# A change to a kernel

A Trainium2 kernel in raw Bass. Each change is traced through the code before it is run; then its result is given, and at the end why.

## The inputs

The reference program's inputs, by name, type and shape:

~~~text
x: float32 [6250, 64]
src: int32 [206250]
dst: int32 [206250]
edge_attr_32: float32 [206250, 32]
L0_gnn_W1: float32 [160, 64]
L0_gnn_b1: float32 [64]
L0_gnn_W2: float32 [64, 64]
L0_gnn_b2: float32 [64]
L0_gnn_Wa1: float32 [160, 64]
L0_gnn_ba1: float32 [64]
L0_gnn_Wa2: float32 [64, 1]
L0_gnn_ba2: float32 [1]
L0_gnn_Wu1: float32 [128, 64]
L0_gnn_bu1: float32 [64]
L0_gnn_Wu2: float32 [64, 64]
L0_gnn_bu2: float32 [64]
~~~

## The kernel

This version passes the check below. Parts that the changes do not touch are left out, as marked.

~~~python
import concourse.bass as bass
from concourse import mybir
# ... lines 3 to 16 stand in the diff
    H2 = 2 * U
    U1 = U + 1
    TG = EDGE_TILES
    GE = TG * P
    NG = -(-C // GE)
    LAST = NG - 1
    TQ = 4
# ... lines 24 to 30 stand in the diff
    NBT = 4
    NB = NT // NBT
    NPAIR = (NT + 1) // 2
    UT = 8
    UB = NT // UT
    RING = 6
# ... lines 37 to 43 stand in the diff
    p_tab = nc.dram_tensor("p_tab", (N, H2), F32).ap()
    q_tab = nc.dram_tensor("q_tab", (N, H2), F32).ap()
    ctx = ExitStack()
    with ctx:
        def sb(name, shape, dt=F32):
            return ctx.enter_context(nc.sbuf_tensor(name, shape, dt))
        def sem(name):
            return ctx.enter_context(nc.semaphore(name))
        def flat(t):
            return t[:].rearrange("p a b -> p (a b)")
        ident = sb("ident", [P, P])
        iota = sb("iota", [P, P])
        row_no = sb("row_no", [P, 1])
        ones = sb("ones", [P, P])
        tile0 = sb("tile0", [P, NT])
        mask = sb("mask", [P, TL])
# ... lines 60 to 65 stand in the diff
        wu1d = sb("wu1d", [P, P])
        wu1a = sb("wu1a", [U, U])
        wu2d = sb("wu2d", [P, P])
        bu1c = sb("bu1c", [P, 1])
        bu2b = sb("bu2b", [P, D])
# ... lines 71 to 82 stand in the diff
        wsum = sb("wsum", [P, 2])
        zp = sb("zp", [P, 1])
# ... lines 85 to 87 left out
        bad1 = sb("bad1", [1, 4])
        flag = sb("flag", [1, 1], I32)
# ... lines 90 to 102 stand in the diff
        lgb = sb("lgb", [P, 4 * TG])
        qmax = sb("qmax", [32, 1])
# ... lines 105 to 113 left out
        zall = sb("zall", [P, 1])
# ... lines 115 to 142 stand in the diff
        (base_ok, baseB_done, baseB_ok, var_ok, hn_ok, hT_done, h_ok, p_done, p_act, p_dve, q_done, q_ok) = (
            sem(n) for n in ("base_ok", "baseB_done", "baseB_ok", "var_ok", "hn_ok", "hT_done", "h_ok",
                             "p_done", "p_act", "p_dve", "q_done", "q_ok"))
        row_st = [sem(f"row_st{i}") for i in range(RING)]
        ef_ld = [sem("ef_ld0"), sem("ef_ld1")]
        src_ld = [sem("src_ld0"), sem("src_ld1")]
# ... lines 149 to 155 stand in the diff
        (w_ok, wm_ok, v_ok, part_done, acc_ok, ref_ok) = (
            sem(n) for n in ("w_ok", "wm_ok", "v_ok", "part_done", "acc_ok", "ref_ok"))
        (bad_ok, misfit_ok, flag_ok) = (sem(n) for n in ("bad_ok", "misfit_ok", "flag_ok"))
        (ws_ok, zp_ok, refx_ok, scaled_ok, zall_done, zall_ok, rz_ok) = (
            sem(n) for n in ("ws_ok", "zp_ok", "refx_ok", "scaled_ok", "zall_done", "zall_ok", "rz_ok"))
# ... lines 161 to 170 left out
        def wait(eng, s, n):
            if not (isinstance(n, int) and n <= 0):
                eng.wait_ge(s, n)
# ... lines 174 to 180 left out
        def rows_of(b):
            return P if b < UB else U
# ... lines 183 to 191 left out
        def is_last(g):
            return isinstance(g, int) and g == LAST
        def following(g):
# ... lines 195 to 215 stand in the diff
        out_t = out[0:(NT - 1) * P, :].rearrange("(t p) d -> p t d", p=P)
# ... lines 217 to 219 left out
        def _(sp):
            for h in (0, 2):
                t0, t1 = PIECES[h][0], min(PIECES[h][1], NT - 1)
# ... lines 223 to 238 stand in the diff
            sp.dma_start(w2e[U:U1, :], b2[None, :]).then_inc(w_ld2, 16)
            for j in range(2):
                half = slice(j * D, (j + 1) * D)
                sp.dma_start(bu1c[half, :], bu1[:, None]).then_inc(w_ld2, 16)
            sp.dma_start(b_q[:, 0:U], b1[None, :].broadcast_to([P, U])).then_inc(w_ld2, 16)
# ... lines 244 to 250 stand in the diff
                sp.dma_start(wu2d[half, half], Wu2).then_inc(w_ld2, 16)
            def store_rows(tab, tab_t, b, i):
                if b < NB:
                    sp.dma_start(tab_t[:, b * NBT:(b + 1) * NBT, :], rows[:, i % RING, :, :]).then_inc(row_st[i % RING], 16)
                else:
                    sp.dma_start(tab[(NT - 1) * P:N, :], rows[0:LT, i % RING, 0, :]).then_inc(row_st[i % RING], 16)
            for b in range(NB + 1):
# ... lines 258 to 283 stand in the diff
                if b < UB:
                    sp.dma_start(out_t[:, b * UT:(b + 1) * UT, :], y[:, b % 2, :, :]).then_inc(out_st[b % 2], 16)
# ... lines 286 to 290 left out
        def _(pool):
# ... lines 292 to 295 left out
            nc.gpsimd.memset(mask[:], 0.0).then_inc(zeroed, 1)
# ... lines 297 to 302 stand in the diff
            nc.gpsimd.affine_select(out=ident[:], in_=ident[:], compare_op=ALU.not_equal, fill=1.0,
                                    base=0, pattern=[[-1, P]], channel_multiplier=1).then_inc(ident_ok, 1)
            nc.gpsimd.affine_select(out=mask[:], in_=mask[:], compare_op=ALU.is_gt, fill=1.0,
                                    base=DUP, pattern=[[-P, TL]], channel_multiplier=-1).then_inc(const_ok, 1)
            rows_stored(pool, NB + 1)
            def gather(g, a):
                if g < 2:
                    pool.wait_ge(src_ld[g], 16)
                for q in range(tiles(g) // TQ):
                    if g > 1:
                        if q == 3:
                            pool.wait_ge(tile_ok, g - 1)
# ... lines 315 to 321 stand in the diff
            groups(pool, gather)
            pool.wait_ge(flag_ok, 1)
            misfit = pool.value_load(flag[0:1, 0:1], min_val=0, max_val=1)
            with pool.If(misfit == 1):
                nc.gpsimd.iota(tile0[:], [[P, NT]], base=0, channel_multiplier=0,
                               allow_small_or_imprecise_dtypes=True).then_inc(g_step, 1)
                def gather_all(g):
                    pool.wait_ge(g_start, g + 1)
# ... lines 330 to 336 stand in the diff
                                                bass.IndirectOffsetOnAxis(src_i[:, t:t + 1], 0)).then_inc(g_gath, 16)
                        pool.indirect_dma_start(p_rows[:, 1, t * H2:(t + 1) * H2], None, q_tab,
# ... lines 339 to 344 left out
        def _(act):
# ... lines 346 to 377 left out
            for b in range(NB + 1):
# ... lines 379 to 381 left out
                if b == 1:
# ... lines 383 to 407 stand in the diff
                if not (isinstance(g, int) and g == 0):
                    nc.scalar.activation(fade[:, a:a + 1], neg_max[:, bass.ds(g - 1, 1)], ACT.Exp, scale=-1.0, bias=nm).then_inc(w_ok, 1)
# ... lines 410 to 431 stand in the diff
            act.wait_ge(ref_ok, 2 * LAST + 1)
# ... lines 433 to 437 left out
            misfit = act.value_load(flag[0:1, 0:1], min_val=0, max_val=1)
            with act.If(misfit == 1):
# ... lines 440 to 446 stand in the diff
                group_any(0)
                with act.Fori(1, LAST) as g:
# ... lines 449 to 456 left out
        def _(pe):
# ... lines 458 to 466 left out
            def table_rows(b, w, done):
                for t in range(tiles_of(b)):
                    k, half = t // 2, slice(t % 2 * D, (t % 2 + 1) * D)
                    last = nc.tensor.matmul(ps_p[b % 2][t % 2][:, k * H2:(k + 1) * H2], hP[half, (2 * b + k) * P:(2 * b + k + 1) * P], w[half, :],
# ... lines 471 to 473 left out
            for b in range(NB + 1):
# ... lines 475 to 477 left out
                wait(pe, p_act, by_act(b - 2))
                wait(pe, p_dve, by_dve(b - 2))
# ... lines 480 to 486 stand in the diff
                    pe.wait_ge(p_dve, by_dve(NB))
                wait(pe, q_ok, b - 1)
# ... lines 489 to 493 left out
            nc.tensor.matmul(ps_ww[0:U1, 0:U], w2T[:], wu1a[:], start=True, stop=True).then_inc(ww_done, 1)
            pe.wait_ge(ww_ok, 2)
# ... lines 496 to 509 stand in the diff
                pe.wait_ge(hot_ok, 2 * g + 2)
                wait(pe, acc_ok, g)
                T = tiles(g)
# ... lines 513 to 515 left out
                for t in range(T):
                    last = nc.tensor.matmul(ps_part[0:U1, 0:WIN], v[:, t, :], hot[:, t * WIN:(t + 1) * WIN], start=(t == 0), stop=(t == T - 1))
                last.then_inc(part_done, 1)
# ... lines 519 to 532 stand in the diff
                wait(pe, su_ok, b - 5)
                nc.tensor.matmul(ps_u[b][0:rows_of(b), 0:n], wu1d[:, 0:rows_of(b)], hP[:, b * UT // 2 * P:b * UT // 2 * P + n], start=True, stop=False)
# ... lines 535 to 546 stand in the diff
                if t in (0, TL // 2):
                    pe.wait_ge(hot_ok, 2 * LAST + 1 + 2 * t // TL)
# ... lines 549 to 551 left out
                last = nc.tensor.matmul(ps_part[0:U1, 0:WIN], v[:, t, :], hot[:, t * WIN:(t + 1) * WIN], start=(t == 0), stop=(t == TL - 1))
            last.then_inc(part_done, 1)
            pe.wait_ge(flag_ok, 1)
# ... lines 555 to 568 stand in the diff
                    pe.wait_ge(g_gmax, g + 1)
                    nc.tensor.matmul(ps_small[:, 0:1], ones[0:1, :], gmax[:], start=True, stop=True).then_inc(g_maxB, 1)
                    pe.wait_ge(g_v, g + 1)
                    def tile_sums(i):
                        pe.wait_ge(g_hot, i + 1)
                        for t in range(T):
                            last = nc.tensor.matmul(ps_part[0:U1, 0:P], v[:, t, :], hot_g[:, t, :], start=(t == 0), stop=(t == T - 1))
# ... lines 576 to 580 left out
                with pe.Fori(1, LAST) as g:
                    group_any(g)
# ... lines 583 to 590 stand in the diff
                n = (units(b) + 1) // 2
                pe.wait_ge(scaled_ok, b + 1)
                for j in range(min(2, units(b))):
                    cols = acc[:, b * UT * P:(b * UT + units(b)) * P].rearrange("p (t n) -> p t n", n=P)[:, j::2, :]
                    last = nc.tensor.matmul(ps_u[b][j * U:(j + 1) * U, 0:n * P].rearrange("p (t n) -> p t n", n=P), wws[:], cols,
                                            start=False, stop=True)
                last.then_inc(u_done, 1)
            def new_rows(b):
                pe.wait_ge(su_ok, b + 1)
                wait(pe, y_ok, b - 1)
                for k in range((units(b) + 1) // 2):
# ... lines 602 to 608 stand in the diff
                    own_part(6)
# ... lines 610 to 613 left out
        def _(dve):
            steps = [0]
            def chain(ins):
                steps[0] += 1
                ins.then_inc(dve_step, 1)
                dve.wait_ge(dve_step, steps[0])
# ... lines 620 to 662 left out
            normalise(1)
# ... lines 664 to 688 stand in the diff
            chain(nc.vector.tensor_copy(bu2c, bu2b[:]))
            chain(nc.vector.tensor_copy(iota_c, iota[:]))
            dve.wait_ge(ww_done, 2)
            nc.vector.tensor_copy(ww[:], ps_ww[0:U1, 0:U]).then_inc(ww_ok, 1)
            nc.vector.memset(zp[:], 0.0)
# ... lines 694 to 706 stand in the diff
                nc.vector.tensor_scalar(flag[:], bad1[:, 2:3], 0.0, None, ALU.is_gt).then_inc(flag_ok, 1)
            def one_hots(g, k):
                T = tiles(g)
                t0, n = k * (T // 2), T // 2
                nc.vector.tensor_tensor(hot[:, t0 * WIN:(t0 + n) * WIN].rearrange("p (t n) -> p t n", t=n),
                                        iota_c[:, 0:WIN].unsqueeze(1).broadcast_to([P, n, WIN]),
                                        rel[:, bass.ds(g * TG + t0, n)].unsqueeze(2).broadcast_to([P, n, WIN]), ALU.is_equal).then_inc(hot_ok, 1)
# ... lines 714 to 723 stand in the diff
                win = acc[:, bass.ds(node, WIN)]
                nc.vector.scalar_tensor_tensor(win, win, fade[0:U1, a:a + 1], ps_part[0:U1, 0:WIN], ALU.mult, ALU.add).then_inc(acc_ok, 1)
# ... lines 726 to 735 left out
            def weigh(T, a, ab):
                nc.vector.tensor_reduce(wsum[:, a:a + 1], ps_w[:, 0:T], AX.X, ALU.add)
                return nc.vector.tensor_tensor(v[:, 0:T, :], s2[:, ab, 0:T, 0:U1], ps_w[:, 0:T].unsqueeze(2).broadcast_to([P, T, U1]), ALU.mult)
# ... lines 739 to 749 stand in the diff
                nc.vector.tensor_scalar(lgb[:, 0:T], lg[:, 0:T], ba2c[:], None, ALU.add).then_inc(lg_ok, 1)
# ... lines 751 to 753 left out
            def lane_max(g):
                T = tiles(g)
# ... lines 756 to 775 left out
            def group(g, a):
# ... lines 777 to 794 left out
                if late:
# ... lines 796 to 801 stand in the diff
            def last_group(g, a):
# ... lines 803 to 821 left out
            def total_weight(zall_done, zall_ok, rz_ok, scale_ok):
                dve.wait_ge(zall_done, 1)
                nc.vector.tensor_copy(zall[:], ps_zall).then_inc(zall_ok, 1)
                dve.wait_ge(zall_ok, 1)
# ... lines 826 to 831 stand in the diff
                    worst_fit()
                if g == 2:
                    nc.vector.tensor_tensor(x_sb[:], x_sb[:], bu2c.unsqueeze(1).broadcast_to([P, NT, D]), ALU.add).then_inc(x_ok, 1)
            node_before, node = last_group(LAST, 0)
# ... lines 836 to 841 left out
            dve.wait_ge(ref_ok, 2 * LAST)
            set_ref(LAST, node)
            dve.wait_ge(w_ok, 2 * NG)
            nc.vector.tensor_tensor(ps_w[:, 0:TL], ps_w[:, 0:TL], mask[:], ALU.mult).then_inc(wm_ok, 1)
            dve.wait_ge(wm_ok, 1)
            nc.vector.tensor_tensor(v[:, 0:TL, :], s2[:, 0, 0:TL, 0:U1], ps_w[:, 0:TL].unsqueeze(2).broadcast_to([P, TL, U1]), ALU.mult).then_inc(v_ok, 1)
            one_hots(LAST, 1)
            nc.vector.tensor_reduce(wsum[:, 0:1], ps_w[:, 0:TL], AX.X, ALU.add).then_inc(ws_ok, 1)
            dve.wait_ge(ws_ok, 1)
            nc.vector.scalar_tensor_tensor(zp[:], zp[:], fade[:, 0:1], wsum[:, 0:1], ALU.mult, ALU.add).then_inc(zp_ok, 1)
            total_weight(zall_done, zall_ok, rz_ok, scale_ok)
            misfit = dve.value_load(flag[0:1, 0:1], min_val=0, max_val=1)
            with dve.If(misfit == 1):
# ... lines 855 to 859 left out
                def group_any(g):
# ... lines 861 to 863 left out
                    T = tiles(g)
                    def link(ins):
                        k[0] += 1
                        ins.then_inc(g_dve, 1)
                        dve.wait_ge(g_dve, g * per_group + k[0])
# ... lines 869 to 876 stand in the diff
                    nc.vector.tensor_reduce(pmax[:], lgb[:, 0:T], AX.X, ALU.max).then_inc(g_pmax, 1)
# ... lines 878 to 937 left out
_INS = ["x"] + ["L0_gnn_" + n for n in ("W1", "b1", "W2", "b2", "Wa1", "ba1", "Wa2", "ba2", "Wu1", "bu1", "Wu2", "bu2")]
def kernel(**inputs):
# ... lines 940 to 942 left out
    P = 128
    GE = EDGE_TILES * P
    full = N_EDGES // GE * GE
    last = -(-(N_EDGES - full) // (4 * P)) * 4 * P
    edges = np.concatenate([np.arange(full), np.arange(N_EDGES - last, N_EDGES)])
    src, dst, ef = (np.ascontiguousarray(inputs[n])[edges] for n in ("src", "dst", "edge_attr_32"))
# ... lines 949 to 962 stand in the diff
    args.append(nc.dram_tensor("out", inputs["x"].shape, F32, kind="ExternalOutput").ap())
# ... lines 964 to 966 left out
~~~

## The check

Each version is built for the chip and then run in the instruction-level simulator with its race detector on. The run must end, and the outputs must be finite and agree with the reference within bounds. A version can fail by a data race, a semaphore race, a deadlock, NaN or inf, wrong values, a read of memory that it has not written, or a refusal by the build. The simulator fills memory that was never written with NaN and refuses most reads of bytes that still belong to an earlier tile. The race detector takes semaphore waits and drains, with what follows from them, as order. Queue order serves between TensorE's matmuls and transposes, except in the row-tile case below; on another engine it does not order a compute instruction's write after an earlier compute instruction's read, whatever the distance. It also counts as data races, when nothing orders them, two engines on one PSUM bank and 32-partition quadrant, reads included; two matmuls from different row tiles of one tiling mode into one bank and quadrant; and two Pool instructions in which different Q7 cores both read or both write the same 16 partitions, the cores being counted from each operand's start partition. A wait on an engine's compute instruction covers its earlier compute instructions. Most reads of SBUF or PSUM bytes last written under another tensor's name are refused, padding included.

## Change 1, to the kernel above

~~~diff
--- before.py
+++ after.py
@@ -3,14 +3,16 @@
 from contextlib import ExitStack
 N_EDGES = 206250
 EDGE_TILES = 20
+TILE = 128
 F32 = mybir.dt.float32
 I32 = mybir.dt.int32
 ALU = mybir.AluOpType
 ACT = mybir.ActivationFunctionType
 AX = mybir.AxisListType
-def build(nc, x, src, dst, dst_row, efT, W1, b1, W2, b2, Wa1, ba1, Wa2, ba2, Wu1, bu1, Wu2, bu2, out):
+def build(nc, x, src, dst, dst_h, ef_h, W1, b1, W2, b2, Wa1, ba1, Wa2, ba2, Wu1, bu1, Wu2, bu2, out):
     N, D = x.shape
-    DE, C = efT.shape
+    C = TILE * src.shape[1]
+    DE = W1.shape[0] - 2 * D
     U = W2.shape[0]
     E = N_EDGES
     P = 128
@@ -24,7 +26,13 @@
     NQ = TG // TQ
     TL = (C - LAST * GE) // P
     DUP = C - E
-    WIN = P - DE
+    WIN = 96
+    QW = DE
+    HB = 2 * QW
+    NQT = C // (TQ * P)
+    QH = TQ // 2 * P
+    GH = NQ * QH
+    SLOTS = 3
     NT = -(-N // P)
     NP = NT * P
     LT = N - (NT - 1) * P
@@ -37,7 +45,7 @@
     ACT_ODD = 6
     assert NT == NB * NBT + 1 and NT == UB * UT + 1 and NG % 2 == 1 and NB == 12
     assert 0 <= DUP < P and TL % TQ == 0 and TL > 2 * TQ and src.shape == (P, C // P)
-    assert H2 == P and 2 * D == P and U == D and DE * TQ == P
+    assert H2 == P and 2 * D == P and U == D and 2 * HB == P and dst_h.shape == (2, C // 2) and ef_h.shape == (HB, C // 2) and NG + NQT <= 512
     PIECES = [(0, 4 * NBT), (4 * NBT, 8 * NBT), (8 * NBT, NT)]
     EPS = 1e-5
     LOW = -3.0e38
@@ -60,6 +68,7 @@
         w_p = sb("w_p", [P, H2])
         w_q = sb("w_q", [P, H2])
         b_q = sb("b_q", [P, H2])
+        row_in = sb("row_in", [P, 2])
         wa2 = sb("wa2", [P, U])
         ba2c = sb("ba2c", [P, 1])
         w2e = sb("w2e", [U1, U])
@@ -71,12 +80,11 @@
         x_sb = sb("x_sb", [P, NT, D])
         hP = sb("hP", [P, NPAIR * P])
         stat = sb("stat", [P, 6, NT])
-        first_i = sb("first_i", [1, NG], I32)
-        first_f = sb("first_f", [1, NG])
-        base_f = sb("base_f", [1, NG])
-        base_i = sb("base_i", [1, NG], I32)
-        base = sb("base", [P, NG])
-        row_of = sb("row_of", [P, NG])
+        first_i = sb("first_i", [1, NQT], I32)
+        first_f = sb("first_f", [1, NQT])
+        bases_f = sb("bases_f", [1, NG + NQT])
+        bases_i = sb("bases_i", [1, NG + NQT], I32)
+        base = sb("base", [P, NG + NQT])
         back = sb("back", [1, NG])
         bad = sb("bad", [P, 3])
         last_neg = sb("last_neg", [P, 1])
@@ -90,13 +98,14 @@
         src_all = sb("src_all", [P, C // P], I32)
         src_i = sb("src_i", [P, TG], I32)
         dst_g = sb("dst_g", [P, TG], I32)
-        dst_b = sb("dst_b", [WIN, TG * P], I32)
+        dst_b = sb("dst_b", [P, GH], I32)
         rel = sb("rel", [P, C // P])
         rel_g = sb("rel_g", [P, 2, TG])
-        q_win = sb("q_win", [P, 2, H2])
+        q_win = sb("q_win", [P, 2, NQ, H2])
         p_rows = sb("p_rows", [P, 2, TG * H2])
         hot = sb("hot", [P, TG * WIN])
-        comb = sb("comb", [P, 2, TG * P])
+        comb = sb("comb", [P, 2, GH])
+        sq = sb("sq", [P, NT, D])
         s2 = sb("s2", [P, 2, TG, 2 * U1])
         prod = sb("prod", [P, 3 * TQ, U])
         lg = sb("lg", [P, TG])
@@ -115,28 +124,30 @@
         rz = sb("rz", [P, 1])
         s2_all = s2[:].rearrange("p a t u -> p (a t u)")
         dst_i = s2_all[:, 0:C // P].bitcast(I32)
+        rel_q = hot[:, 0:C // P]
         rows = s2_all[:, C // P:C // P + RING * NBT * H2].rearrange("p (a t u) -> p a t u", a=RING, t=NBT)
         xc = flat(p_rows)[:, 0:2 * NPAIR * D].rearrange("p (t d) -> p t d", d=D)
-        sq = flat(comb)[:, 0:NT * D].rearrange("p (t d) -> p t d", d=D)
         su = flat(p_rows)[:, 0:2 * UT * D].rearrange("p (a n) -> p a n", a=2)
         y = s2_all[:, 0:2 * UT * D].rearrange("p (a t d) -> p a t d", a=2, t=UT)
         hot_g = s2[:, 1].rearrange("p t u -> p (t u)")[:, 0:TG * P].rearrange("p (t n) -> p t n", t=TG)
-        bank = [ctx.enter_context(nc.psum_tensor(f"bank{i}", [P, 512], F32)) for i in range(8)]
-        ps_z = bank[0:NQ]
+        z = ctx.enter_context(nc.psum_tensor("z", [P, SLOTS, 2, 512], F32))
+        bank = [z[:, i // 2, i % 2, :] for i in range(2 * SLOTS)] + [ctx.enter_context(nc.psum_tensor(f"bank{i}", [P, 512], F32)) for i in (6, 7)]
+        node_no = bank[7][:, 3 * P:3 * P + 2 * NQ].rearrange("p (a q) -> p a q", a=2)
         ps_small = bank[5]
         ps_part = bank[6]
-        ps_w = ps_small[:, 2 * P:2 * P + TG]
+        ps_w = ps_part[:, 2 * P:2 * P + TG]
         iota_c = bank[7][:, 0:P]
         wa2c = bank[7][:, P:P + U]
         bu2c = bank[7][:, 2 * P:2 * P + D]
         ps_hT = bank[0:2]
         ps_p = [[bank[2], bank[3]], [bank[4], bank[6]]]
         ps_ww = bank[5]
-        ps_u = [bank[3], bank[4], bank[0], bank[1], bank[2], bank[5], bank[3]]
+        ps_u = [bank[2], bank[3], bank[4], bank[5], bank[0], bank[1], bank[2]]
         ps_zall = bank[7][:, 2 * P + D:2 * P + D + 1]
         ps_y = [bank[6], bank[7]]
         (zeroed, blank, ident_ok, const_ok, w_ld, w_ld2, first_ld, x_ok, low_ok, dve_step) = (
             sem(n) for n in ("zeroed", "blank", "ident_ok", "const_ok", "w_ld", "w_ld2", "first_ld", "x_ok", "low_ok", "dve_step"))
+        node_ok = sem("node_ok")
         xc_ok, sq_ok, std_ok, ww_done, ww_ok, scale_ok = (
             sem(n) for n in ("xc_ok", "sq_ok", "std_ok", "ww_done", "ww_ok", "scale_ok"))
         x_ld = [sem(f"x_ld{h}") for h in range(len(PIECES))]
@@ -149,7 +160,7 @@
         dst_ld, dst_b_ld = sem("dst_ld"), sem("dst_b_ld")
         win_ld = [sem("win_ld0"), sem("win_ld1")]
         gath = [[sem(f"gath{a}{q}") for q in range(NQ)] for a in range(2)]
-        (row_ok, rel_ok, hot_ok, abs_ok, comb_ok) = (sem(n) for n in ("row_ok", "rel_ok", "hot_ok", "abs_ok", "comb_ok"))
+        (rel_ok, hot_ok, own_ok) = (sem(n) for n in ("rel_ok", "hot_ok", "own_ok"))
         tile_ok = sem("tile_ok")
         (z_done, z_ok, silu_ok, s_ok, lg_ok, qmax_ok, qmaxB_ok, top_ok, negm_ok) = (
             sem(n) for n in ("z_done", "z_ok", "silu_ok", "s_ok", "lg_ok", "qmax_ok", "qmaxB_ok", "top_ok", "negm_ok"))
@@ -195,21 +206,33 @@
             return tuple(g + k if not isinstance(g, int) or g + k <= LAST else None for k in (1, 2))
         def tiles(g):
             return TL if is_last(g) else TG
+        def quarters(g):
+            return tiles(g) // TQ
+        def slot(g, q):
+            return z[:, (g * NQ + q) % SLOTS, :, 0:QH]
+        def windows_landed(g):
+            return 32 * (NQ * (g // 2) + quarters(g))
         def per(a, g, n):
             return (g - a) * (n // 2) + n
         def halves(t):
-            return t.rearrange("p (t h u) -> p t h u", t=TQ, h=2)
+            return t.rearrange("p b (k u) -> p b k u", u=U)
+        def pairs(t):
+            return t.rearrange("p (b k u) -> p b (k u)", b=2, u=H2)
         def silu_rows(a, q):
             return s2[:, a, q * TQ:(q + 1) * TQ, :].rearrange("p t (h u) -> p t h u", h=2)[:, :, :, 0:U]
-        def load_window(eng, g, a):
-            node = eng.value_load(base_i[0:1, bass.ds(g, 1)], min_val=0, max_val=N - WIN)
-            eng.dma_start(q_win[0:WIN, a, :], q_tab[bass.ds(node, WIN), :]).then_inc(win_ld[a], 16)
+        def load_windows(eng, g, a):
+            for q in range(quarters(g)):
+                node = eng.value_load(bases_i[0:1, bass.ds(NG + g * NQ + q, 1)], min_val=0, max_val=N - QW)
+                for h in range(2):
+                    eng.dma_start(q_win[h * HB:h * HB + QW, a, q, :], q_tab[bass.ds(node, QW), :]).then_inc(win_ld[a], 16)
         def load_ef(eng, g, a, s):
-            T = tiles(g)
-            eng.dma_start(comb[WIN:P, a, 0:T * P], efT[:, bass.ds(g * GE, T * P)]).then_inc(s, 16)
+            n = quarters(g) * QH
+            for h in range(2):
+                eng.dma_start(comb[h * HB + QW:(h + 1) * HB, a, 0:n], ef_h[h * QW:(h + 1) * QW, bass.ds(g * GH, n)]).then_inc(s, 16)
         def load_dst_b(eng, g):
-            T = tiles(g)
-            eng.dma_start(dst_b[:, 0:T * P], dst_row[:, bass.ds(g * GE, T * P)].broadcast_to([WIN, T * P])).then_inc(dst_b_ld, 16)
+            n = quarters(g) * QH
+            for h in range(2):
+                eng.dma_start(dst_b[h * HB:h * HB + QW, 0:n], dst_h[h:h + 1, bass.ds(g * GH, n)].broadcast_to([QW, n])).then_inc(dst_b_ld, 16)
         x_t = x[0:(NT - 1) * P, :].rearrange("(t p) d -> p t d", p=P)
         p_t = p_tab[0:(NT - 1) * P, :].rearrange("(t p) d -> p t d", p=P)
         q_t = q_tab[0:(NT - 1) * P, :].rearrange("(t p) d -> p t d", p=P)
@@ -223,16 +246,15 @@
                 sp.dma_start(x_sb[:, t0:t1, :], x_t[:, t0:t1, :]).then_inc(x_ld[h], 16)
             sp.wait_ge(zeroed, 1)
             sp.dma_start(x_sb[0:LT, NT - 1, :], x[(NT - 1) * P:N, :]).then_inc(x_ld[2], 16)
-            with nc.allow_non_contiguous_dma(reason="one dst of each group"):
-                sp.dma_start(first_i[:, 0:LAST], dst_row[:, 0:LAST * GE].rearrange("a (g e) -> a g e", e=GE)[:, :, 0]).then_inc(first_ld, 16)
-            sp.dma_start(first_i[:, LAST:NG], dst_row[:, LAST * GE:LAST * GE + 1]).then_inc(first_ld, 16)
+            with nc.allow_non_contiguous_dma(reason="one dst of each quarter"):
+                sp.dma_start(first_i[:], dst_h[0:1, :].rearrange("a (q e) -> a q e", e=QH)[:, :, 0]).then_inc(first_ld, 16)
             sp.dma_start(src_all[:, 0:TG], src[:, 0:TG]).then_inc(src_ld[0], 16)
             sp.dma_start(src_all[:, TG:C // P], src[:, TG:C // P]).then_inc(src_ld[1], 16)
             sp.dma_start(dst_i, dst).then_inc(dst_ld, 16)
-            load_dst_b(sp, 0)
-            for a in range(2):
-                sp.dma_start(q_win[WIN:P, a, 0:U], W1[2 * D:2 * D + DE, :]).then_inc(w_ld2, 16)
-                sp.dma_start(q_win[WIN:P, a, U:H2], Wa1[2 * D:2 * D + DE, :]).then_inc(w_ld2, 16)
+            for h in range(2):
+                w_rows = q_win[h * HB + QW:(h + 1) * HB].rearrange("p a q u -> p (a q) u")
+                sp.dma_start(w_rows[:, :, 0:U], W1[2 * D:2 * D + DE, :].unsqueeze(1).broadcast_to([DE, 2 * NQ, U])).then_inc(w_ld2, 16)
+                sp.dma_start(w_rows[:, :, U:H2], Wa1[2 * D:2 * D + DE, :].unsqueeze(1).broadcast_to([DE, 2 * NQ, U])).then_inc(w_ld2, 16)
             sp.dma_start(wa2[:], Wa2.rearrange("a b -> b a").broadcast_to([P, U])).then_inc(w_ld2, 16)
             sp.dma_start(ba2c[:], ba2[None, :].broadcast_to([P, 1])).then_inc(w_ld2, 16)
             sp.dma_start(w2e[0:U, :], W2).then_inc(w_ld2, 16)
@@ -244,7 +266,8 @@
             sp.dma_start(b_q[:, U:H2], ba1[None, :].broadcast_to([P, U])).then_inc(w_ld2, 16)
             sp.dma_start(bu2b[:], bu2[None, :].broadcast_to([P, D])).then_inc(w_ld2, 16)
             sp.dma_start(wu1a[:], Wu1[D:D + U, :]).then_inc(w_ld2, 16)
-            sp.wait_ge(blank, 3)
+            sp.wait_ge(blank, 4)
+            load_dst_b(sp, 0)
             for j in range(2):
                 half = slice(j * D, (j + 1) * D)
                 sp.dma_start(wu1d[half, half], Wu1[0:D, :]).then_inc(w_ld2, 16)
@@ -258,26 +281,28 @@
                 sp.wait_ge(p_act, by_act(b))
                 wait(sp, p_dve, by_dve(b))
                 store_rows(p_tab, p_t, b, b)
-            sp.wait_ge(var_ok, 3)
-            load_ef(sp, 0, 0, ef_ld[0])
-            load_ef(sp, 1, 1, ef_ld[1])
             for b in range(NB + 1):
                 sp.wait_ge(q_ok, b + 1)
                 store_rows(q_tab, q_t, b, NB + 1 + b)
             sp.wait_ge(base_ok, 1)
             rows_stored(sp, 2 * (NB + 1))
-            load_window(sp, 0, 0)
-            load_window(sp, 1, 1)
-            sp.wait_ge(abs_ok, 2)
+            load_windows(sp, 0, 0)
+            sp.wait_ge(own_ok, 1)
             load_dst_b(sp, 1)
+            load_ef(sp, 0, 0, ef_ld[0])
+            load_windows(sp, 1, 1)
+            sp.wait_ge(own_ok, 2)
+            load_dst_b(sp, 2)
+            load_ef(sp, 1, 1, ef_ld[1])
             def load_group(g, a):
                 nxt2 = following(g)[1]
                 if nxt2 is not None:
-                    sp.wait_ge(abs_ok, 2 * g + 4)
-                    load_dst_b(sp, nxt2)
                     sp.wait_ge(z_done, (g + 1) * NQ)
+                    load_windows(sp, nxt2, a)
+                    sp.wait_ge(own_ok, g + 3)
+                    if nxt2 < LAST:
+                        load_dst_b(sp, nxt2 + 1)
                     load_ef(sp, nxt2, a, ef_ld[a])
-                    load_window(sp, nxt2, a)
             groups(sp, load_group)
             for b in range(UB + 1):
                 sp.wait_ge(y_ok, b + 1)
@@ -297,6 +322,7 @@
             nc.gpsimd.memset(xc[:, NT, :], 0.0).then_inc(blank, 1)
             nc.gpsimd.memset(wu1d[:], 0.0).then_inc(blank, 1)
             nc.gpsimd.memset(wu2d[:], 0.0).then_inc(blank, 1)
+            nc.gpsimd.memset(dst_b[:], 0).then_inc(blank, 1)
             nc.gpsimd.iota(iota[:], [[1, P]], base=0, channel_multiplier=0, allow_small_or_imprecise_dtypes=True).then_inc(const_ok, 1)
             nc.gpsimd.iota(row_no[:], [[0, 1]], base=0, channel_multiplier=-1, allow_small_or_imprecise_dtypes=True).then_inc(const_ok, 1)
             pool.wait_ge(zeroed, 3)
@@ -315,7 +341,7 @@
                         else:
                             pool.wait_ge(z_ok, (g - 2) * NQ + q + 1)
                     for t in range(q * TQ, (q + 1) * TQ):
-                        if g > 1 and t == 3 * TQ + 1:
+                        if g > 1 and t == 3 * TQ + 2:
                             pool.wait_ge(z_ok, (g - 2) * NQ + q + 1)
                         pool.indirect_dma_start(p_rows[:, a, t * H2:(t + 1) * H2], None, p_tab,
                                                 bass.IndirectOffsetOnAxis(src_all[:, g * TG + t:g * TG + t + 1], 0)).then_inc(gath[a][q], 16)
@@ -330,7 +356,7 @@
                     pool.dma_start(dst_g[:, 0:tiles(g)], dst[:, bass.ds(g * TG, tiles(g))]).then_inc(g_ld, 16)
                     pool.dma_start(src_i[:, 0:tiles(g)], src[:, bass.ds(g * TG, tiles(g))]).then_inc(g_ld, 16)
                     load_ef(pool, g, 0, g_ld)
-                    pool.wait_ge(g_ld, (g + 1) * 48)
+                    pool.wait_ge(g_ld, (g + 1) * 64)
                     pool.sem_inc(turn, 1)
                     for t in range(tiles(g)):
                         pool.indirect_dma_start(p_rows[:, 0, t * H2:(t + 1) * H2], None, p_tab,
@@ -383,25 +409,10 @@
                     square(2)
                 if b == 3:
                     root(3, *PIECES[2])
-            HALF = [(0, 2 * TQ * P), (2 * TQ * P, TG * P)]
-            def one_hot_abs(g, a, k):
-                c0, c1 = HALF[k][0], min(HALF[k][1], tiles(g) * P)
-                if k == 0:
-                    act.wait_ge(dst_b_ld, 16 * (g + 1))
-                    wait(act, z_done, (g - 1) * NQ)
-                nc.scalar.activation(comb[0:WIN, a, c0:c1], dst_b[:, c0:c1], ACT.Abs, bias=row_of[0:WIN, bass.ds(g, 1)]).then_inc(abs_ok, 1)
-            def one_hot_relu(g, a, k):
-                c0, c1 = HALF[k][0], min(HALF[k][1], tiles(g) * P)
-                act.wait_ge(abs_ok, 2 * g + k + 1)
-                nc.scalar.activation(comb[0:WIN, a, c0:c1], comb[0:WIN, a, c0:c1], ACT.Relu, scale=-1.0, bias=ones[0:WIN, 0:1]).then_inc(comb_ok, 1)
-            act.wait_ge(row_ok, 1)
-            for g in range(2):
-                for k in range(2):
-                    one_hot_abs(g, g, k)
-                    one_hot_relu(g, g, k)
             nc.scalar.activation(ref[:], ones[0:U1, 0:1].broadcast_to([U1, NP]), ACT.Copy, scale=LOW).then_inc(low_ok, 1)
             def weights(g, a):
                 act.wait_ge(negm_ok, 4 * (g + 1))
+                wait(act, part_done, g)
                 nm = neg_max[:, bass.ds(g, 1)]
                 act.sem_inc(turn, 1)
                 nc.scalar.activation(ps_w[:, 0:tiles(g)], lgb[:, 0:tiles(g)], ACT.Exp, bias=nm).then_inc(w_ok, 1)
@@ -410,22 +421,13 @@
                 else:
                     nc.scalar.activation(fade[:, a:a + 1], row_no[:], ACT.Exp).then_inc(w_ok, 1)
             def group(g, a):
-                nxt2 = following(g)[1]
                 if is_last(g):
                     weights(g - 1, 1 - a)
-                for q in range(tiles(g) // TQ):
+                for q in range(quarters(g)):
                     act.wait_ge(z_ok, g * NQ + q + 1)
-                    nc.scalar.activation(silu_rows(a, q), halves(ps_z[q][:]), ACT.Silu).then_inc(silu_ok, 1)
-                    if q == 2:
-                        if g > 0 and not is_last(g):
-                            weights(g - 1, 1 - a)
-                        if nxt2 is not None:
-                            one_hot_abs(nxt2, a, 0)
-                    if q == 3 and nxt2 is not None:
-                        one_hot_relu(nxt2, a, 0)
-                    if q == 4 and nxt2 is not None:
-                        one_hot_abs(nxt2, a, 1)
-                        one_hot_relu(nxt2, a, 1)
+                    nc.scalar.activation(silu_rows(a, q), halves(slot(g, q)), ACT.Silu).then_inc(silu_ok, 1)
+                    if q == 2 and g > 0 and not is_last(g):
+                        weights(g - 1, 1 - a)
             groups(act, group)
             nc.scalar.activation(rz[:], ones[:, 0:1], ACT.Exp)
             weights(LAST, 0)
@@ -440,7 +442,7 @@
                 def group_any(g):
                     for q in range(tiles(g) // TQ):
                         act.wait_ge(g_zok, g * NQ + q + 1)
-                        nc.scalar.activation(silu_rows(0, q), halves(ps_z[q % 2][:]), ACT.Silu).then_inc(g_th, 1)
+                        nc.scalar.activation(silu_rows(0, q), halves(z[:, q % 2, :, 0:QH]), ACT.Silu).then_inc(g_th, 1)
                     act.wait_ge(g_negm, g + 1)
                     nc.scalar.activation(ps_w[:, 0:tiles(g)], lgb[:, 0:tiles(g)], ACT.Exp, bias=neg_max[:, 1:2]).then_inc(g_w, 1)
                     nc.scalar.activation(fade[:, 0:1], neg_max[:, 0:1], ACT.Exp, scale=-1.0, bias=neg_max[:, 1:2]).then_inc(g_w, 1)
@@ -480,7 +482,7 @@
                 table_rows(b, w_p, p_done)
                 if b == 9:
                     pe.wait_ge(base_ok, 1)
-                    nc.tensor.matmul(ps_small[:, 0:NG], ones[0:1, :], base_f[:], start=True, stop=True).then_inc(baseB_done, 1)
+                    nc.tensor.matmul(ps_small[:, 0:NG + NQT], ones[0:1, :], bases_f[:], start=True, stop=True).then_inc(baseB_done, 1)
             for b in range(NB + 1):
                 if b == 0:
                     pe.wait_ge(p_act, by_act(NB))
@@ -496,14 +498,14 @@
             pe.wait_ge(q_ok, NB + 1)
             def zmm(g, a, q):
                 if q == 0:
-                    pe.wait_ge(ef_ld[a], per(a, g, 16))
-                    pe.wait_ge(win_ld[a], per(a, g, 16))
-                wait(pe, silu_ok, (g - 1) * NQ + q + 1)
-                if q in (0, 2):
-                    pe.wait_ge(comb_ok, 2 * g + 1 + q // 2)
-                for t in range(q * TQ, (q + 1) * TQ):
-                    last = nc.tensor.matmul(ps_z[q][:, (t % TQ) * H2:(t % TQ + 1) * H2], comb[:, a, t * P:(t + 1) * P], q_win[:, a, :],
-                                            start=True, stop=True)
+                    pe.wait_ge(ef_ld[a], per(a, g, 32))
+                    pe.wait_ge(win_ld[a], windows_landed(g))
+                wait(pe, silu_ok, g * NQ + q + 1 - SLOTS)
+                out = slot(g, q)
+                for k in range(TQ // 2):
+                    for h in range(2):
+                        rows_h, cols = slice(h * HB, (h + 1) * HB), slice(q * QH + k * P, q * QH + (k + 1) * P)
+                        last = nc.tensor.matmul(out[:, h, k * H2:(k + 1) * H2], comb[rows_h, a, cols], q_win[rows_h, a, q, :], start=True, stop=True)
                 last.then_inc(z_done, 1)
             def sums(g):
                 pe.wait_ge(v_ok, g + 1)
@@ -519,14 +521,12 @@
             def group(g, a):
                 nxt = following(g)[0]
                 late = not (isinstance(g, int) and g == 0)
-                quarters = range(tiles(nxt) // TQ) if nxt is not None else []
-                for q in [q for q in (0,) if q in quarters]:
-                    zmm(nxt, 1 - a, q)
-                for q in [q for q in (1, 2) if q in quarters]:
+                qs = range(quarters(nxt)) if nxt is not None else []
+                for q in [q for q in (0, 1) if q in qs]:
                     zmm(nxt, 1 - a, q)
                 if late:
                     sums(g - 1)
-                for q in [q for q in (3, 4) if q in quarters]:
+                for q in [q for q in (2, 3, 4) if q in qs]:
                     zmm(nxt, 1 - a, q)
             def own_part(b):
                 n = (units(b) + 1) // 2 * P
@@ -535,12 +535,10 @@
             for q in range(NQ):
                 zmm(0, 0, q)
             groups(pe, group)
-            pe.wait_ge(silu_ok, (LAST - 1) * NQ + 5)
-            own_part(0)
-            own_part(1)
-            pe.wait_ge(silu_ok, LAST * NQ + TL // TQ)
-            for b in range(2, 5):
-                own_part(b)
+            for q in range(TL // TQ):
+                pe.wait_ge(silu_ok, LAST * NQ + q + 1)
+                own_part(2 * q)
+                own_part(2 * q + 1)
             pe.wait_ge(acc_ok, LAST)
             pe.wait_ge(v_ok, NG)
             for t in range(TL):
@@ -555,14 +553,16 @@
             misfit = pe.value_load(flag[0:1, 0:1], min_val=0, max_val=1)
             with pe.If(misfit == 1):
                 def group_any(g):
-                    pe.wait_ge(g_ld, (g + 1) * 48)
+                    pe.wait_ge(g_ld, (g + 1) * 64)
                     T = tiles(g)
                     for q in range(T // TQ):
                         wait(pe, g_zok, g * NQ + q - 1)
                         pe.sem_inc(turn, 1)
-                        for t in range(q * TQ, (q + 1) * TQ):
-                            last = nc.tensor.matmul(ps_z[q % 2][:, (t % TQ) * H2:(t % TQ + 1) * H2], comb[WIN:P, 0, t * P:(t + 1) * P], q_win[WIN:P, 0, :],
-                                                    start=True, stop=True)
+                        for k in range(TQ // 2):
+                            for h in range(2):
+                                rows_h, cols = slice(h * HB + QW, (h + 1) * HB), slice(q * QH + k * P, q * QH + (k + 1) * P)
+                                last = nc.tensor.matmul(z[:, q % 2, h, k * H2:(k + 1) * H2], comb[rows_h, 0, cols], q_win[rows_h, 0, 0, :],
+                                                        start=True, stop=True, skip_group_check=True)
                         last.then_inc(g_z, 1)
                     pe.wait_ge(g_pmax, g + 1)
                     nc.tensor.transpose(ps_small[0:1, 0:P], pmax[:], ident[:]).then_inc(g_maxT, 1)
@@ -583,8 +583,8 @@
                 group_any(LAST)
                 pe.wait_ge(g_zp, 1)
                 nc.tensor.matmul(ps_zall, ones[:], zp[:], start=True, stop=True).then_inc(g_zall, 1)
-                own_part(2)
-                own_part(3)
+                for b in range(6):
+                    own_part(b)
                 pe.wait_ge(g_scale, 1)
             pe.wait_ge(scale_ok, 1)
             def aggregate(b):
@@ -602,7 +602,6 @@
                     n = D * min(2, units(b) - 2 * k)
                     last = nc.tensor.matmul(ps_y[b % 2][:, k * P:k * P + n], su[0:n, b % 2, k * P:(k + 1) * P], wu2d[0:n, 0:n], start=True, stop=True)
                 last.then_inc(y_done, 1)
-            own_part(5)
             for b in range(UB + 1):
                 aggregate(b)
                 if b == 1:
@@ -664,25 +663,38 @@
             variance(2)
             inverse_root(2, *PIECES[2])
             normalise(2)
-            dve.wait_ge(first_ld, 32)
+            dve.wait_ge(first_ld, 16)
             chain(nc.vector.tensor_copy(first_f[:], first_i[:]))
-            chain(nc.vector.tensor_scalar(base_f[:], first_f[:], float(N - WIN), None, ALU.min))
-            nc.vector.tensor_copy(base_i[:], base_f[:]).then_inc(base_ok, 1)
+            nc.vector.tensor_scalar(bases_f[:, 0:NG], first_f[:, ::NQ], float(N - WIN), None, ALU.min)
+            chain(nc.vector.tensor_scalar(bases_f[:, NG:], first_f[:], float(N - QW), None, ALU.min))
+            nc.vector.tensor_copy(bases_i[:], bases_f[:]).then_inc(base_ok, 1)
             for b in range(ACT_ODD, NB):
                 take_p(b)
             dve.wait_ge(baseB_done, 1)
             dve.wait_ge(const_ok, 4)
-            nc.vector.tensor_scalar(row_of[:], ps_small[:, 0:NG], -1.0, row_no[:], ALU.mult, ALU.add).then_inc(row_ok, 1)
-            nc.vector.tensor_copy(base[:], ps_small[:, 0:NG]).then_inc(baseB_ok, 1)
+            nc.vector.tensor_copy(base[:], ps_small[:, 0:NG + NQT]).then_inc(baseB_ok, 1)
+            chain(nc.vector.tensor_scalar(row_in[:, 0:1], row_no[:], float(-HB), float(HB), ALU.is_le, ALU.mult))
+            chain(nc.vector.tensor_tensor(row_in[:, 1:2], row_no[:], row_in[:, 0:1], ALU.add))
             dve.wait_ge(w_ld2, WS)
             for b in range(NB + 1):
                 take_q(b)
+            dve.wait_ge(baseB_ok, 1)
+            def own_nodes(g, a):
+                n = quarters(g)
+                nc.vector.tensor_scalar(node_no[:, a, 0:n], base[:, NG + g * NQ:NG + g * NQ + n], row_in[:, 1:2], None, ALU.add).then_inc(node_ok, 1)
+                dve.wait_ge(node_ok, g + 1)
+                dve.wait_ge(dst_b_ld, 32 * (g + 1))
+                wait(dve, z_done, (g - 1) * NQ)
+                nc.vector.tensor_tensor(comb[:, a, 0:n * QH].rearrange("p (q e) -> p q e", e=QH), dst_b[:, 0:n * QH].rearrange("p (q e) -> p q e", e=QH),
+                                        node_no[:, a, 0:n].unsqueeze(2).broadcast_to([P, n, QH]), ALU.is_equal).then_inc(own_ok, 1)
+            own_nodes(0, 0)
             dve.wait_ge(dst_ld, 16)
-            dve.wait_ge(baseB_ok, 1)
             CG = LAST * TG
             nc.vector.tensor_tensor(rel[:, 0:CG].rearrange("p (g t) -> p g t", t=TG), dst_i[:, 0:CG].rearrange("p (g t) -> p g t", t=TG),
                                     base[:, 0:LAST].unsqueeze(2).broadcast_to([P, LAST, TG]), ALU.subtract).then_inc(rel_ok, 1)
             nc.vector.tensor_scalar(rel[:, CG:CG + TL], dst_i[:, CG:CG + TL], base[:, LAST:NG], None, ALU.subtract).then_inc(rel_ok, 1)
+            nc.vector.tensor_tensor(rel_q.rearrange("p (q t) -> p q t", t=TQ), dst_i.rearrange("p (q t) -> p q t", t=TQ),
+                                    base[:, NG:].unsqueeze(2).broadcast_to([P, NQT, TQ]), ALU.subtract).then_inc(rel_ok, 1)
             dve.wait_ge(ww_done, 1)
             nc.vector.tensor_copy(w2T[:], ps_ww[0:U, 0:U1]).then_inc(ww_ok, 1)
             chain(nc.vector.tensor_copy(wa2c, wa2[:]))
@@ -694,13 +706,18 @@
             rows_stored(dve, 2 * (NB + 1))
             chain(nc.vector.memset(s2[:, :, :, U:U1], 1.0))
             def worst_fit():
-                dve.wait_ge(rel_ok, 2)
-                chain(nc.vector.tensor_tensor(back[:, 0:LAST], base_f[:, 0:LAST], base_f[:, 1:NG], ALU.subtract))
+                dve.wait_ge(rel_ok, 3)
+                chain(nc.vector.tensor_tensor(back[:, 0:LAST], bases_f[:, 0:LAST], bases_f[:, 1:NG], ALU.subtract))
                 chain(nc.vector.tensor_reduce(bad1[:, 0:1], back[:, 0:LAST], AX.X, ALU.max))
                 chain(nc.vector.tensor_reduce(bad[:, 0:1], rel[:], AX.X, ALU.max))
                 chain(nc.vector.tensor_reduce(bad[:, 1:2], rel[:], AX.X, ALU.min))
                 chain(nc.vector.tensor_scalar(bad[:, 0:1], bad[:, 0:1], float(1 - WIN), None, ALU.add))
-                nc.vector.scalar_tensor_tensor(bad[:, 2:3], bad[:, 1:2], -1.0, bad[:, 0:1], ALU.mult, ALU.max).then_inc(bad_ok, 1)
+                chain(nc.vector.scalar_tensor_tensor(bad[:, 2:3], bad[:, 1:2], -1.0, bad[:, 0:1], ALU.mult, ALU.max))
+                chain(nc.vector.tensor_reduce(bad[:, 0:1], rel_q, AX.X, ALU.max))
+                chain(nc.vector.tensor_reduce(bad[:, 1:2], rel_q, AX.X, ALU.min))
+                chain(nc.vector.tensor_scalar(bad[:, 0:1], bad[:, 0:1], float(1 - QW), None, ALU.add))
+                chain(nc.vector.scalar_tensor_tensor(bad[:, 0:1], bad[:, 1:2], -1.0, bad[:, 0:1], ALU.mult, ALU.max))
+                nc.vector.tensor_tensor(bad[:, 2:3], bad[:, 2:3], bad[:, 0:1], ALU.max).then_inc(bad_ok, 1)
             def set_flag():
                 dve.wait_ge(misfit_ok, 1)
                 chain(nc.vector.tensor_tensor(bad1[:, 2:3], bad1[:, 1:2], bad1[:, 0:1], ALU.max))
@@ -714,10 +731,11 @@
             def set_ref(g, node):
                 nc.vector.tensor_scalar(ref[:, bass.ds(node, WIN)], ones[0:U1, 0:WIN], neg_max[0:U1, bass.ds(g, 1)], -1.0, ALU.mult, ALU.mult).then_inc(ref_ok, 1)
             def base_node(g):
-                return dve.value_load(base_i[0:1, bass.ds(g, 1)], min_val=0, max_val=N - WIN)
+                return dve.value_load(bases_i[0:1, bass.ds(g, 1)], min_val=0, max_val=N - WIN)
             def add_part(g, a, node=None):
                 node = base_node(g) if node is None else node
                 dve.wait_ge(part_done, g + 1)
+                dve.wait_ge(w_ok, 2 * (g + 2))
                 if g == 1:
                     nc.vector.tensor_reduce(bad1[:, 1:2], ps_part[0:1, P:2 * P], AX.X, ALU.max).then_inc(misfit_ok, 1)
                     set_flag()
@@ -739,11 +757,13 @@
             def add_rows(g, a, q):
                 dve.wait_ge(z_done, g * NQ + q + 1)
                 dve.wait_ge(gath[a][q], per(a, g, 16 * TQ))
-                n = 0
+                zq = slot(g, q)
+                got = pairs(p_rows[:, a, q * TQ * H2:(q + 1) * TQ * H2])
                 if q == 3:
-                    n = H2
-                    nc.vector.tensor_tensor(ps_z[q][:, 0:n], ps_z[q][:, 0:n], p_rows[:, a, q * 512:q * 512 + n], ALU.add).then_inc(tile_ok, 1)
-                nc.vector.tensor_tensor(ps_z[q][:, n:], ps_z[q][:, n:], p_rows[:, a, q * 512 + n:(q + 1) * 512], ALU.add).then_inc(z_ok, 1)
+                    nc.vector.tensor_tensor(zq[:, 0, :], zq[:, 0, :], got[:, 0, :], ALU.add).then_inc(tile_ok, 1)
+                    nc.vector.tensor_tensor(zq[:, 1, :], zq[:, 1, :], got[:, 1, :], ALU.add).then_inc(z_ok, 1)
+                else:
+                    nc.vector.tensor_tensor(zq, zq, got, ALU.add).then_inc(z_ok, 1)
             def biased(g):
                 T = tiles(g)
                 dve.wait_ge(s_ok, (g + 1) * 4)
@@ -796,6 +816,8 @@
                     one_hots(g - 1, 0)
                     one_hots(g - 1, 1)
                     weighted(g - 1, 1 - a)
+                if following(g)[1] is not None:
+                    own_nodes(g + 2, a)
                 if g == LAST - 1:
                     add_rows(g, a, 3)
                     add_rows(g, a, 4)
@@ -826,6 +848,7 @@
                 nc.vector.reciprocal(rz[:], zall[:]).then_inc(rz_ok, 1)
                 dve.wait_ge(rz_ok, 1)
                 nc.vector.tensor_scalar(wws[:], ww[:], rz[0:U1, :], None, ALU.mult).then_inc(scale_ok, 1)
+            own_nodes(1, 1)
             for g in range(LAST):
                 group(g, g % 2)
                 if g == 0:
@@ -869,8 +892,10 @@
                     dve.wait_ge(g_gath, g * 32 * TG + 32 * T)
                     for q in range(T // TQ):
                         dve.wait_ge(g_z, g * NQ + q + 1)
-                        link(nc.vector.tensor_tensor(ps_z[q % 2][:], ps_z[q % 2][:], p_rows[:, 0, q * 512:(q + 1) * 512], ALU.add))
-                        nc.vector.tensor_tensor(ps_z[q % 2][:], ps_z[q % 2][:], p_rows[:, 1, q * 512:(q + 1) * 512], ALU.add).then_inc(g_zok, 1)
+                        zq = z[:, q % 2, :, 0:QH]
+                        cols = slice(q * TQ * H2, (q + 1) * TQ * H2)
+                        link(nc.vector.tensor_tensor(zq, zq, pairs(p_rows[:, 0, cols]), ALU.add))
+                        nc.vector.tensor_tensor(zq, zq, pairs(p_rows[:, 1, cols]), ALU.add).then_inc(g_zok, 1)
                         logits(0, q, q + 1, g_th, g * NQ + q + 1, g_silu, (g * NQ + q) * 2)
                     dve.wait_ge(g_silu, (g * NQ + T // TQ) * 2)
                     link(nc.vector.tensor_scalar(lgb[:, 0:T], lg[:, 0:T], ba2c[:], None, ALU.add))
@@ -949,14 +974,14 @@
     laid = {
         "src": src.reshape(-1, P).T,
         "dst": dst.reshape(-1, P).T,
-        "dst_row": dst.reshape(1, -1),
-        "efT": ef.T,
+        "dst_h": dst.reshape(-1, 2, 2 * P).transpose(1, 0, 2).reshape(2, -1),
+        "ef_h": ef.reshape(-1, 2, 2 * P, ef.shape[1]).transpose(1, 3, 0, 2).reshape(2 * ef.shape[1], -1),
     }
     for name in _INS:
         laid[name] = inputs[name]
     nc = bacc.Bacc("TRN2", target_bir_lowering=False, num_devices=1)
     arrays, args = {}, []
-    for name in ["x", "src", "dst", "dst_row", "efT"] + _INS[1:]:
+    for name in ["x", "src", "dst", "dst_h", "ef_h"] + _INS[1:]:
         a = np.ascontiguousarray(laid[name])
         arrays[name] = a
         args.append(nc.dram_tensor(name, a.shape, mybir.dt.from_np(a.dtype), kind="ExternalInput").ap())
~~~

### Trace

**1. The diff, hunk by hunk.**
- Signature and sizes: `dst_h` and `ef_h` replace `dst_row` and `efT`. C=206336, NG=81, LAST=80, TL=12, DUP=86, NQT=403, QW=32, HB=64, QH=256, GH=1280, SLOTS=3.
- SBUF: `row_in`, `bases_f`, `bases_i`, wider `base`, half-size `dst_b` and `comb`, five-quarter `q_win`, separate `sq`, and `rel_q` over `hot`.
- PSUM: `z` takes six banks. `ps_w` moves from bank 5 to bank 6, columns 256 on. `node_no` takes bank 7, and `ps_u` is reordered.
- Semaphores: `node_ok` and `own_ok` come; `row_ok`, `abs_ok` and `comb_ok` go.
- SP: one window per quarter, loaded twice, with `dst_b` and `comb` loads gated by `own_ok`.
- Pool: a `dst_b` memset, a shifted wait in `gather`, and `g_ld` counted by 64.
- ACT: Abs/Relu one-hots removed, three z slots, and `weights` waits `part_done`.
- PE: 484-column base broadcast, row-tiled `zmm`, reordered zmm/sums, and moved `own_part` calls.
- DVE: `own_nodes`, quarter fit test, a `w_ok` wait in `add_part`, and `add_rows` on slots.
- Host: new layouts.

**2. Shapes.** NG+NQT = 484 fp32 columns fit one bank. `dst_h` ends at 80·1280+768 = 103168 = C/2. `rel_q` needs 1612 of `hot`'s 1920 columns. SBUF growth is about 8 KiB in net; the total cannot be formed.

**3. Do the row tiles share a bank?** In `zmm`, h=0 uses partitions 0–63 and writes `out[:, 0, ...]`; h=1 uses 64–127 and writes `out[:, 1, ...]`. Each h is a separate 512-word bank. For g=0, quarters 0, 1, 2, 3 take slots 0, 1, 2, 0, and q=3 waits `silu_ok` 1. A middle one, (40,0), has index 200, slot 2, and waits 198. The last group starts at index 400, hence slots 1, 2, 0, which match banks 2,3 / 4,5 / 0,1 in `ps_u`. The separate h banks close the question.

**4. Load counts.** `win_ld[0]` must reach 160 for g=0, 320 for g=2 and 32·203 for g=80; each quarter issues two DMAs of 16. `ef_ld` wants 32, 64 and 1312 = 32·41. `dst_b_ld` wants 32, 64, 96. SP loads `dst_b` of group 1 after `own_ok` 1 and of group 2 after `own_ok` 2, before DVE needs them in `own_nodes(1, 1)` and `own_nodes(2, ...)`. No cycle shows in these lines.

**5. Is `comb` complete before PE reads it?** `own_nodes` writes all 128 partitions, so the edge-feature DMA must follow. SP waits `own_ok` 1 before `load_ef(sp, 0, ...)` and `own_ok` g+3 before later loads. `zmm` waits `ef_ld`, which carries the DVE write too. The unused rows of `dst_b` come from the memset, and SP waits `blank` 4 before loading into it. Reuse waits `z_done`.

**6. Scratch in `hot`.** `rel_q` is written in setup and read in `worst_fit` after group 0. `one_hots` starts in group 1 because group 0 is not late, and the fit reads are chained or followed by waits. No overwrite is found.

**7. Does the new one-hot select the right node?** `row_no` has `channel_multiplier=-1`, so it is −p. The old `row_of` was −base−p and Abs gave |dst−base−p|. Now `row_in[:, 0:1]` is 64 for p≥64, so `row_in[:, 1:2]` is −(p mod 64). The line `base[...], row_in[:, 1:2], None, ALU.add` gives base−r, with r the window row. The window row r holds `q_tab` node base+r. With base 1000, row 3 compares dst against 997 rather than 1003. Only r=0 matches for ordinary sorted quarters, and most edges lose their q row, biases included. The values stay finite and become wrong. `rel_q` tests the correct difference, so the fallback is not raised by it.

**8. Can `ps_w` share bank 6 with `ps_part` in the main loop?** `weights(g)` waits `part_done` g, so sums(g−1) is finished. `add_part(g)` waits `w_ok` 2(g+2), hence ACT's write for g+1 is over. In `weigh`, the reduce of `ps_w` precedes the multiply that leads to `v_ok`, and PE waits `v_ok` before its matmuls. The next ACT write again waits `part_done`. The order is closed for full groups. Exact placement of `add_part` stands in left-out lines.

**9. Is the final group ordered the same way?** DVE multiplies `ps_w` by the mask, waits `wm_ok`, and builds v with `.then_inc(v_ok, 1)`. It then issues `one_hots(LAST, 1)`, and only after that `nc.vector.tensor_reduce(wsum[:, 0:1], ps_w[:, 0:TL], ...).then_inc(ws_ok, 1)`. That reduce reads bank 6 on all four quadrants.

PE waits `acc_ok` 80 and `v_ok` 81. At t=0 it waits `hot_ok` 161, satisfied by the earlier first half; at t=6 it waits 162, before the reduce in DVE order. Its matmuls write `ps_part[0:U1, 0:WIN]`, 65 partitions of bank 6, hence quadrants 0–2.

What orders t=0 through t=5 against the reduce? `v_ok` is incremented before it, neither `hot_ok` value covers it, and DVE takes no wait on `part_done` there. The Trainium skill's PSUM page says TensorE writing while VectorE reads one bank and quadrant collides, disjoint columns included. Earlier, `ps_w` lay in bank 5 and the pair was harmless.

Three lines inside this PE loop are left out. A wait there on `ws_ok` or `zp_ok` at t=0 would close it, but none is printed, and the two-part `hot_ok` wait is arranged to let PE start before the second half.

**10. Remaining places.** `node_no` is fp32 in PSUM and is the only PSUM input beside `dst_b` in SBUF, so the operand rule holds. Bank 5 is read for `base` and `ww` before `zmm`, with `pe.wait_ge(ww_ok, 2)` between. `own_part(6)` reuses bank 2 after `su_ok` 1. The four `w_ld2` increments for edge weights remain four.

**11. Weighing.** Two faults stand. The sign in `node_no` makes the values wrong on every schedule, but that shows only when outputs are compared. The unordered reduce of `ps_w` against the last `ps_part` matmuls is a PSUM bank conflict that the detector would report during the run. The forecast is a data race, with wrong values next should the left-out PE lines hold the missing order.

Verdict before the run: it fails with a data race (chance of passing: 2 in 100).

### Result

The version failed with a data race.

~~~text
PsumBankConflict: PSUM bank conflict (core 0): PE WRITE(bank6) and the earlier DVE READ(bank6) both use PSUM bank 6, partitions 0-31, and nothing orders them: the earlier instruction is DVE instruction #2518 and engine PE is only synchronized with DVE instructions through #2516.
Prior Instruction I-24417 : DVE TensorReduce out=[dt.float32@wsum_set:[[2, 128], [1, 1]]] in=[dt.float32@bank6_set+256:[[512, 128], [1, 12]]] op=AluOpType.add axis=AxisListType.X  update:S[ws_ok]++1
Current Instruction I-18022 :  PE Matmult wait:S[hot_ok]>=161 out=[dt.float32@bank6_set:[[512, 65], [1, 96]]] in=[dt.float32@hot_set:[[1920, 128], [1, 96]], dt.float32@v_set:[[1300, 128], [1, 65]]] start_tensor_calc=True stop_tensor_calc=False tile_size=(128, 128) tile_position=(0, 0) 
~~~

## Trying a fix

Step 9 found this: #2518 is the `ws_ok` reduce of bank 6, while PE's `hot_ok` 161 matmul knows DVE only through #2516, the `v_ok` multiply two earlier. Moving the reduce ahead of `v_ok` closes it. Step 7's sign and the `w_ok` count are mended too.

~~~diff
--- before.py
+++ after.py
@@ -682,5 +682,5 @@
             def own_nodes(g, a):
                 n = quarters(g)
-                nc.vector.tensor_scalar(node_no[:, a, 0:n], base[:, NG + g * NQ:NG + g * NQ + n], row_in[:, 1:2], None, ALU.add).then_inc(node_ok, 1)
+                nc.vector.tensor_scalar(node_no[:, a, 0:n], base[:, NG + g * NQ:NG + g * NQ + n], row_in[:, 1:2], None, ALU.subtract).then_inc(node_ok, 1)
                 dve.wait_ge(node_ok, g + 1)
                 dve.wait_ge(dst_b_ld, 32 * (g + 1))
@@ -736,5 +736,5 @@
                 node = base_node(g) if node is None else node
                 dve.wait_ge(part_done, g + 1)
-                dve.wait_ge(w_ok, 2 * (g + 2))
+                dve.wait_ge(w_ok, min(2 * (g + 2), 2 * NG))
                 if g == 1:
                     nc.vector.tensor_reduce(bad1[:, 1:2], ps_part[0:1, P:2 * P], AX.X, ALU.max).then_inc(misfit_ok, 1)
@@ -868,7 +868,7 @@
             nc.vector.tensor_tensor(ps_w[:, 0:TL], ps_w[:, 0:TL], mask[:], ALU.mult).then_inc(wm_ok, 1)
             dve.wait_ge(wm_ok, 1)
+            nc.vector.tensor_reduce(wsum[:, 0:1], ps_w[:, 0:TL], AX.X, ALU.add).then_inc(ws_ok, 1)
             nc.vector.tensor_tensor(v[:, 0:TL, :], s2[:, 0, 0:TL, 0:U1], ps_w[:, 0:TL].unsqueeze(2).broadcast_to([P, TL, U1]), ALU.mult).then_inc(v_ok, 1)
             one_hots(LAST, 1)
-            nc.vector.tensor_reduce(wsum[:, 0:1], ps_w[:, 0:TL], AX.X, ALU.add).then_inc(ws_ok, 1)
             dve.wait_ge(ws_ok, 1)
             nc.vector.scalar_tensor_tensor(zp[:], zp[:], fade[:, 0:1], wsum[:, 0:1], ALU.mult, ALU.add).then_inc(zp_ok, 1)
~~~

PE's wait for `v_ok` 81 now covers the reduce, and `wm_ok` still precedes it, so no bank 6 read is left open there. Subtracting −(p mod 64) gives base+r, the node each window row holds. The `w_ok` target stays the same through group 79 and cannot exceed the 162 increments if the last group is added by `add_part`. A conflict after this point, in left-out lines, is the remaining risk. Chance of passing: 77 in 100.

The patched version passed the check.

The run confirms the patch under the check; the patched version was not run on a chip. Moving the reduce cures the race and gives up its overlap with the last `ps_part` matmuls. No run tested the other two hunks alone: `ALU.subtract` follows from printed lines, but "the `w_ok` count are mended too" is a guess, since no printed line calls `add_part` for the last group.

## Why change 1 failed

The deciding rule is the check's: two engines on one PSUM bank and quadrant need an order, reads included, and a wait on an engine's compute instruction covers that instruction and its earlier compute instructions, not later ones. Before the change `ps_w` lay in `ps_small`, bank 5, away from `ps_part`, so the late reduce was harmless.

The Trainium skill's PSUM page says that such an overlap raises `PSUM_COLLISION` even at disjoint columns, and that colliding reads mostly return wrong data. A chip run could thus be harmed if the two overlap.

The trace in hindsight. The forecast was right, and step 9 decided it. Its doubt about the three left-out PE lines is settled: the run shows that no wait covering the reduce stood before the t=0 matmul. The exact place of `add_part` in step 8 still rests on left-out lines. Step 7's second fault follows from the printed lines, and the patched version mends it with `ALU.subtract`; the first run stopped before any output was compared, so no run showed the wrong values.

To carry over. When a PSUM region moves into another region's bank, list every access to it, late reductions included. For each pair of accesses by two engines to one quadrant of that bank, check that waits or drains order the two, one way or the other. A wait on an instruction's increment does not cover what that engine issues later.
